# Moving the first expert chunk's SiLU and gating product into the tail of the second attention, on ScalarE and VectorE

A Trainium2 kernel in raw Bass, reviewed for correctness before it was run.

## The reference

~~~python
import numpy as np
import jax
import jax.numpy as jnp
def _softmax(x, axis=-1):
    return jax.nn.softmax(x, axis=axis)
def _gelu(x):
    return jax.nn.gelu(x, approximate=True)
def _silu(x):
    return jax.nn.silu(x)
def _sigmoid(x):
    return jax.nn.sigmoid(x)
def _layernorm(x, axis=-1, eps=1e-05):
    m = jnp.mean(x, axis=axis, keepdims=True)
    v = jnp.var(x, axis=axis, keepdims=True)
    return (x - m) / jnp.sqrt(v + eps)
def _scatter_add(tgt, idx, src, axis=0):
    return tgt.at[idx].add(src)
def _segment_sum(src, seg, n):
    return jax.ops.segment_sum(src, seg, n)
kernel_name = 'mk_flamingo_gated_d2_seqx_r8_311dfb'
def setup_inputs(seed: int=0):
    np.random.seed(seed)
    _w = jnp.asarray
    def _rec_inputs():
        import jax
        import jax.numpy as jnp
        _rk = jax.random.key(seed)
        x = 7.22e-05 + 1 * jax.random.normal(jax.random.fold_in(_rk, 1), (4, 512, 128), jnp.float32)
        _lenS = 512 - jax.random.randint(jax.random.fold_in(_rk, 7), (4,), 0, max(1, 512 // 4) + 1, jnp.int32)
        _lenS2 = 32 - jax.random.randint(jax.random.fold_in(_rk, 8), (4,), 0, max(1, 32 // 4) + 1, jnp.int32)
        _ctx_768P = jax.random.normal(jax.random.fold_in(_rk, 11), (4, 16, 96), jnp.float32)
        _ctx_768c = jax.random.dirichlet(jax.random.fold_in(_rk, 511), 0.3 * jnp.ones((16,), jnp.float32), (4, 32))
        _ctx_768t = jnp.einsum('bsk,bkd->bsd', _ctx_768c, _ctx_768P)
        _ctx_768t = _ctx_768t * jax.lax.rsqrt(jnp.mean(jnp.square(_ctx_768t)) + 1e-12) * 0.953939
        ctx_768 = 2.09791e-05 + 1.00001 * (_ctx_768t + 0.3 * jax.random.normal(jax.random.fold_in(_rk, 611), (4, 32, 96), jnp.float32))
        _validS = jnp.arange(512)[None, :] < _lenS[:, None]
        _validS2 = jnp.arange(32)[None, :] < _lenS2[:, None]
        _causal = jnp.tril(jnp.ones((512, 512), dtype=bool))
        mask_BxS2_bf1 = jnp.ones((4, 32), dtype=bool)
        _g = jax.random.normal(jax.random.fold_in(_rk, 9001), (2, 2), jnp.float32)
        _g = jnp.sign(_g) * jnp.maximum(jnp.abs(_g), 1.0) + (_g == 0) * 1.0
        g_xattn = _g[0]
        g_ffn = _g[1]
        return (x, ctx_768, mask_BxS2_bf1, g_xattn, g_ffn)
    x, ctx_768, mask_BxS2_bf1, g_xattn, g_ffn = _rec_inputs()
    def _L0_xattn_setup():
        import jax, jax.numpy as jnp
        import numpy as np
        HEADS = 8
        DIM_HEAD = 64
        SCALE = DIM_HEAD ** (-0.5)
        key = jax.random.key(seed)
        ks = jax.random.split(key, 7)
        b, n, m = (4, 256, 128)
        qd, cd, inner = (128, 96, HEADS * DIM_HEAD)
        s = lambda fan_in: 1.0 / np.sqrt(fan_in)
        return {'x': jax.random.normal(ks[0], (b, n, qd), jnp.float32), 'context': jax.random.normal(ks[1], (b, m, cd), jnp.float32), 'Wq': jax.random.normal(ks[2], (qd, inner), jnp.float32) * s(qd), 'Wk': jax.random.normal(ks[3], (cd, inner), jnp.float32) * s(cd), 'Wv': jax.random.normal(ks[4], (cd, inner), jnp.float32) * s(cd), 'Wout': jax.random.normal(ks[5], (inner, qd), jnp.float32) * s(inner), 'bout': jax.random.normal(ks[6], (qd,), jnp.float32) * 0.01}
    _L0_xattn_all = _L0_xattn_setup()
    _L0_xattn_in = {k: v for k, v in _L0_xattn_all.items() if k in ('Wq', 'Wk', 'Wv', 'Wout', 'bout')}
    del _L0_xattn_all
    def _L0_ffn_setup():
        import jax, jax.numpy as jnp
        import numpy as np
        B, T, D = (1, 256, 128)
        E, DFF = (8, 512)
        def _gating(logits):
            S, num_e = logits.shape
            gates = jax.nn.softmax(logits.astype(jnp.float32), axis=1)
            idx1 = jnp.argmax(gates, axis=1)
            mask1 = jax.nn.one_hot(idx1, num_e, dtype=jnp.int32)
            logits_ex1 = jnp.where(mask1.astype(bool), -jnp.inf, logits)
            idx2 = jnp.argmax(logits_ex1, axis=1)
            mask2 = jax.nn.one_hot(idx2, num_e, dtype=jnp.int32)
            loc1 = jnp.cumsum(mask1, axis=0) - 1
            loc2 = jnp.cumsum(mask2, axis=0) - 1 + jnp.sum(mask1, axis=0, keepdims=True)
            loc1_s = jnp.sum(loc1 * mask1, axis=1)
            loc2_s = jnp.sum(loc2 * mask2, axis=1)
            g1 = jnp.sum(gates * mask1, axis=1)
            g2 = jnp.sum(gates * mask2, axis=1)
            denom = jnp.maximum(g1 + g2, jnp.finfo(jnp.float32).eps)
            g1, g2 = (g1 / denom, g2 / denom)
            cap = S
            loc1_sc = jax.nn.one_hot(loc1_s, cap, dtype=jnp.float32)
            loc2_sc = jax.nn.one_hot(loc2_s, cap, dtype=jnp.float32)
            combine = (g1[:, None] * mask1)[:, :, None] * loc1_sc[:, None, :] + (g2[:, None] * mask2)[:, :, None] * loc2_sc[:, None, :]
            dispatch_mask = combine != 0
            return (combine.astype(logits.dtype), dispatch_mask)
        key = jax.random.key(seed)
        k1, k2, k3, k4 = jax.random.split(key, 4)
        x = jax.random.normal(k1, (B, T, D), dtype=jnp.float32)
        Wg = jax.random.normal(k2, (D, E), dtype=jnp.float32) * (1.0 / np.sqrt(D))
        w1 = jax.random.normal(k3, (D, DFF), dtype=jnp.float32) * (1.0 / np.sqrt(D))
        w2 = jax.random.normal(k4, (DFF, D), dtype=jnp.float32) * (1.0 / np.sqrt(DFF))
        return {'x': x, 'Wg': Wg, 'w1': w1, 'w2': w2}
    _L0_ffn_all = _L0_ffn_setup()
    _L0_ffn_in = {k: v for k, v in _L0_ffn_all.items() if k in ('Wg', 'w1', 'w2')}
    del _L0_ffn_all
    def _L1_xattn_setup():
        import jax, jax.numpy as jnp
        import numpy as np
        DIM = 128
        CTX_DIM = 96
        HEADS = 16
        key = jax.random.key(seed)
        ks = jax.random.split(key, 7)
        B, N, M = (4, 512, 32)
        x = jax.random.normal(ks[0], (B, N, DIM), dtype=jnp.float32)
        context = jax.random.normal(ks[1], (B, M, CTX_DIM), dtype=jnp.float32)
        context_mask = jnp.ones((B, M), dtype=bool)
        s_d = 1.0 / np.sqrt(DIM)
        s_c = 1.0 / np.sqrt(CTX_DIM)
        Wq = jax.random.normal(ks[2], (DIM, DIM), dtype=jnp.float32) * s_d
        Wk = jax.random.normal(ks[3], (CTX_DIM, DIM), dtype=jnp.float32) * s_c
        Wv = jax.random.normal(ks[4], (CTX_DIM, DIM), dtype=jnp.float32) * s_c
        Wo = jax.random.normal(ks[5], (DIM, DIM), dtype=jnp.float32) * s_d
        return {'x': x, 'context': context, 'context_mask': context_mask, 'Wq': Wq, 'Wk': Wk, 'Wv': Wv, 'Wo': Wo}
    _L1_xattn_all = _L1_xattn_setup()
    _L1_xattn_in = {k: v for k, v in _L1_xattn_all.items() if k in ('Wq', 'Wk', 'Wv', 'Wo')}
    del _L1_xattn_all
    def _L1_ffn_setup():
        import jax, jax.numpy as jnp
        import numpy as np
        E, K = (8, 4)
        B, S, D = (4, 128, 128)
        H = D * 2 * 4 // 3
        def _swiglu(u, w1, w2, w3):
            h = jnp.einsum('...d,hd->...h', u, w1)
            v = jnp.einsum('...d,hd->...h', u, w2)
            return jnp.einsum('...h,dh->...d', jax.nn.sigmoid(h) * h * v, w3)
        key = jax.random.key(seed)
        ks = jax.random.split(key, 9)
        std = 0.02
        return {'x': jax.random.normal(ks[0], (B, S, D), jnp.float32), 'Wg': jax.random.normal(ks[1], (E, D), jnp.float32) * std, 'routing_bias': jnp.zeros((E,), jnp.float32), 'W1': jax.random.normal(ks[2], (E, H, D), jnp.float32) * std, 'W2': jax.random.normal(ks[3], (E, H, D), jnp.float32) * std, 'W3': jax.random.normal(ks[4], (E, D, H), jnp.float32) * std, 'Ws1': jax.random.normal(ks[5], (H, D), jnp.float32) * std, 'Ws2': jax.random.normal(ks[6], (H, D), jnp.float32) * std, 'Ws3': jax.random.normal(ks[7], (D, H), jnp.float32) * std}
    _L1_ffn_all = _L1_ffn_setup()
    _L1_ffn_in = {k: v for k, v in _L1_ffn_all.items() if k in ('Wg', 'routing_bias', 'W1', 'W2', 'W3', 'Ws1', 'Ws2', 'Ws3')}
    del _L1_ffn_all
    return {'x': x, 'ctx_768': ctx_768, 'mask_BxS2_bf1': mask_BxS2_bf1, 'g_xattn': g_xattn, 'g_ffn': g_ffn, 'L0_xattn_Wq': _L0_xattn_in['Wq'], 'L0_xattn_Wk': _L0_xattn_in['Wk'], 'L0_xattn_Wv': _L0_xattn_in['Wv'], 'L0_xattn_Wout': _L0_xattn_in['Wout'], 'L0_xattn_bout': _L0_xattn_in['bout'], 'L0_ffn_Wg': _L0_ffn_in['Wg'], 'L0_ffn_w1': _L0_ffn_in['w1'], 'L0_ffn_w2': _L0_ffn_in['w2'], 'L1_xattn_Wq': _L1_xattn_in['Wq'], 'L1_xattn_Wk': _L1_xattn_in['Wk'], 'L1_xattn_Wv': _L1_xattn_in['Wv'], 'L1_xattn_Wo': _L1_xattn_in['Wo'], 'L1_ffn_Wg': _L1_ffn_in['Wg'], 'L1_ffn_routing_bias': _L1_ffn_in['routing_bias'], 'L1_ffn_W1': _L1_ffn_in['W1'], 'L1_ffn_W2': _L1_ffn_in['W2'], 'L1_ffn_W3': _L1_ffn_in['W3'], 'L1_ffn_Ws1': _L1_ffn_in['Ws1'], 'L1_ffn_Ws2': _L1_ffn_in['Ws2'], 'L1_ffn_Ws3': _L1_ffn_in['Ws3']}
def reference(x, ctx_768, mask_BxS2_bf1, g_xattn, g_ffn, L0_xattn_Wq, L0_xattn_Wk, L0_xattn_Wv, L0_xattn_Wout, L0_xattn_bout, L0_ffn_Wg, L0_ffn_w1, L0_ffn_w2, L1_xattn_Wq, L1_xattn_Wk, L1_xattn_Wv, L1_xattn_Wo, L1_ffn_Wg, L1_ffn_routing_bias, L1_ffn_W1, L1_ffn_W2, L1_ffn_W3, L1_ffn_Ws1, L1_ffn_Ws2, L1_ffn_Ws3):
    import jax
    import jax.numpy as jnp
    def _L0_xattn_ref(x, context, Wq, Wk, Wv, Wout, bout):
        import jax, jax.numpy as jnp
        import numpy as np
        HEADS = 8
        DIM_HEAD = 64
        SCALE = DIM_HEAD ** (-0.5)
        b, n, _ = x.shape
        m = context.shape[1]
        q = (x @ Wq).reshape(b, n, HEADS, DIM_HEAD)
        k = (context @ Wk).reshape(b, m, HEADS, DIM_HEAD)
        v = (context @ Wv).reshape(b, m, HEADS, DIM_HEAD)
        sim = jnp.einsum('bihd,bjhd->bhij', q, k) * SCALE
        attn = jax.nn.softmax(sim, axis=-1)
        out = jnp.einsum('bhij,bjhd->bihd', attn, v).reshape(b, n, HEADS * DIM_HEAD)
        return out @ Wout + bout
    def _L0_ffn_ref(x, Wg, w1, w2):
        import jax, jax.numpy as jnp
        import numpy as np
        B, T, D = (1, 256, 128)
        E, DFF = (8, 512)
        def _gating(logits):
            S, num_e = logits.shape
            gates = jax.nn.softmax(logits.astype(jnp.float32), axis=1)
            idx1 = jnp.argmax(gates, axis=1)
            mask1 = jax.nn.one_hot(idx1, num_e, dtype=jnp.int32)
            logits_ex1 = jnp.where(mask1.astype(bool), -jnp.inf, logits)
            idx2 = jnp.argmax(logits_ex1, axis=1)
            mask2 = jax.nn.one_hot(idx2, num_e, dtype=jnp.int32)
            loc1 = jnp.cumsum(mask1, axis=0) - 1
            loc2 = jnp.cumsum(mask2, axis=0) - 1 + jnp.sum(mask1, axis=0, keepdims=True)
            loc1_s = jnp.sum(loc1 * mask1, axis=1)
            loc2_s = jnp.sum(loc2 * mask2, axis=1)
            g1 = jnp.sum(gates * mask1, axis=1)
            g2 = jnp.sum(gates * mask2, axis=1)
            denom = jnp.maximum(g1 + g2, jnp.finfo(jnp.float32).eps)
            g1, g2 = (g1 / denom, g2 / denom)
            cap = S
            loc1_sc = jax.nn.one_hot(loc1_s, cap, dtype=jnp.float32)
            loc2_sc = jax.nn.one_hot(loc2_s, cap, dtype=jnp.float32)
            combine = (g1[:, None] * mask1)[:, :, None] * loc1_sc[:, None, :] + (g2[:, None] * mask2)[:, :, None] * loc2_sc[:, None, :]
            dispatch_mask = combine != 0
            return (combine.astype(logits.dtype), dispatch_mask)
        d_model = x.shape[2]
        xs = x.reshape(-1, d_model)
        logits = xs @ Wg
        combine, dispatch_mask = _gating(logits)
        dispatched = jnp.einsum('sec,sm->ecm', dispatch_mask.astype(jnp.float32), xs)
        expert_out = jax.nn.relu(dispatched @ w1) @ w2
        out = jnp.einsum('sec,ecm->sm', combine, expert_out)
        return out.reshape(x.shape)
    def _L1_xattn_ref(x, context, context_mask, Wq, Wk, Wv, Wo):
        import jax, jax.numpy as jnp
        import numpy as np
        DIM = 128
        CTX_DIM = 96
        HEADS = 16
        B, N, _ = x.shape
        M = context.shape[1]
        hd = DIM // HEADS
        scale = hd ** (-0.5)
        q = (x @ Wq).reshape(B, N, HEADS, hd).transpose(0, 2, 1, 3)
        k = (context @ Wk).reshape(B, M, HEADS, hd).transpose(0, 2, 1, 3)
        v = (context @ Wv).reshape(B, M, HEADS, hd).transpose(0, 2, 1, 3)
        scores = jnp.einsum('bhid,bhjd->bhij', q, k) * scale
        max_neg = -jnp.finfo(scores.dtype).max
        scores = jnp.where(context_mask[:, None, None, :], scores, max_neg)
        attn = jax.nn.softmax(scores, axis=-1)
        out = jnp.einsum('bhij,bhjd->bhid', attn, v)
        out = out.transpose(0, 2, 1, 3).reshape(B, N, DIM)
        return out @ Wo
    def _L1_ffn_ref(x, Wg, routing_bias, W1, W2, W3, Ws1, Ws2, Ws3):
        import jax, jax.numpy as jnp
        import numpy as np
        E, K = (8, 4)
        B, S, D = (4, 128, 128)
        H = D * 2 * 4 // 3
        def _swiglu(u, w1, w2, w3):
            h = jnp.einsum('...d,hd->...h', u, w1)
            v = jnp.einsum('...d,hd->...h', u, w2)
            return jnp.einsum('...h,dh->...d', jax.nn.sigmoid(h) * h * v, w3)
        gate = jnp.einsum('bsd,ed->bse', x, Wg) + routing_bias
        _, top_idx = jax.lax.top_k(gate, K)
        mask = jax.nn.one_hot(top_idx, E, dtype=gate.dtype).sum(-2)
        masked_gate = jnp.where(mask > 0, gate, -jnp.inf)
        probs = jax.nn.softmax(masked_gate, axis=-1)
        weights = probs * mask
        out = _swiglu(x, Ws1, Ws2, Ws3)
        h1 = jnp.einsum('bsd,ehd->ebsh', x, W1)
        h2 = jnp.einsum('bsd,ehd->ebsh', x, W2)
        eo = jnp.einsum('ebsh,edh->ebsd', jax.nn.sigmoid(h1) * h1 * h2, W3)
        out = out + jnp.einsum('ebsd,bse->bsd', eo, weights)
        return out
    x = x + jnp.tanh(g_xattn[0]) * _L0_xattn_ref(_layernorm(x, axis=-1), ctx_768, L0_xattn_Wq, L0_xattn_Wk, L0_xattn_Wv, L0_xattn_Wout, L0_xattn_bout)
    x = x + jnp.tanh(g_ffn[0]) * _L0_ffn_ref(_layernorm(x, axis=-1), L0_ffn_Wg, L0_ffn_w1, L0_ffn_w2)
    x = x + jnp.tanh(g_xattn[1]) * _L1_xattn_ref(_layernorm(x, axis=-1), ctx_768, mask_BxS2_bf1, L1_xattn_Wq, L1_xattn_Wk, L1_xattn_Wv, L1_xattn_Wo)
    x = x + jnp.tanh(g_ffn[1]) * _L1_ffn_ref(_layernorm(x, axis=-1), L1_ffn_Wg, L1_ffn_routing_bias, L1_ffn_W1, L1_ffn_W2, L1_ffn_W3, L1_ffn_Ws1, L1_ffn_Ws2, L1_ffn_Ws3)
    return x
_drawn_inputs = setup_inputs
def setup_inputs(seed=0):
    import zlib
    import numpy as np
    out = dict(_drawn_inputs(seed))
    spreads = {'g_ffn': (-1.0, 0.6), 'L1_ffn_routing_bias': (0.0, 0.8)}
    factors = {'L0_xattn_bout': 7.86,
     'L0_ffn_Wg': 8.0,
     'L1_ffn_Wg': 8.0,
     'L1_ffn_W1': 8.0,
     'L1_ffn_W2': 8.0,
     'L1_ffn_W3': 8.0,
     'L1_ffn_Ws1': 8.0,
     'L1_ffn_Ws2': 8.0,
     'L1_ffn_Ws3': 8.0}
    for name, (base, spread) in spreads.items():
        noise = np.random.default_rng([zlib.crc32(name.encode()), seed]).standard_normal(out[name].shape)
        drawn = base * np.exp(spread * noise) if base else spread * noise
        out[name] = jnp.asarray(drawn.astype(out[name].dtype))
    for name, factor in factors.items():
        out[name] = (out[name] * factor).astype(out[name].dtype)
    return out
~~~

## The kernel before

This version passed the check below.

Parts that the change does not touch are left out, as marked.

~~~python
import concourse.bass as bass
from concourse import mybir
from contextlib import ExitStack
ROWS, D = 128, 128
UNITS, TILES = 4, 16
PER_UNIT = TILES // UNITS
UTOK = ROWS * PER_UNIT
KEYS, CTX = 32, 96
HEADS = (8, 16)
HEAD_DIM = (64, 8)
DFF0 = 512
CH0 = DFF0 // ROWS
EXPERTS = 8
HID = D * 2 * 4 // 3
FULL = HID // ROWS
REST = HID - FULL * ROWS
PACK = ROWS // EXPERTS
PACKED = REST // PACK
ENDS = REST - PACKED * PACK
NG = FULL * (1 + EXPERTS) + PACKED + 1
FIRST_GATED = FULL
GATED = NG - FIRST_GATED
CCOLS = 3 * ROWS
PER_LOAD = 3
LOADS = NG // PER_LOAD
assert EXPERTS * ENDS + REST <= ROWS and NG % PER_LOAD == 0
FF0COLS = DFF0 + CH0 * D + EXPERTS + ROWS
EPS = 1e-5
F32_EPS = 1.1920928955078125e-07
LOWEST_BF16 = -3.3895313892515355e38
def flamingo_kernel(nc, x, ctx_wk0, wv0, wq0t, wo0, wkv1, square_w, small, bout, mask, ff0, ew,
                    gate_scratch, out):
    f32, f32r, bf16 = mybir.dt.float32, mybir.dt.float32r, mybir.dt.bfloat16
    ALU, ACT, AX = mybir.AluOpType, mybir.ActivationFunctionType, mybir.AxisListType
    ctx = ExitStack()
    with ctx:
        def sb(name, shape, dt=f32):
            return ctx.enter_context(nc.sbuf_tensor(name, shape, dt))
        def sem(name):
            return ctx.enter_context(nc.semaphore(name))
        X = sb("X", [ROWS, TILES, D])
# ... lines 42 to 46 left out
        GH = [sb(f"g{i}_hi", [ROWS, UNITS, HEADS[i] * KEYS], f32r) for i in range(2)]
        GL = [sb(f"g{i}_lo", [ROWS, UNITS, HEADS[i] * KEYS], f32r) for i in range(2)]
        VW = [sb(f"vw{i}", [ROWS, UNITS * HEADS[i] // 4, D]) for i in range(2)]
# ... lines 50 to 57 left out
        SC = [arena[:, UTOK * i:UTOK * (i + 1)] for i in range(6)]
        PTS = arena[:, 6 * UTOK:14 * UTOK].rearrange("p (i c n) -> p i c n", i=2, c=4)
# ... lines 60 to 64 left out
        KB = arena[:, 0:UNITS * UTOK].rearrange("p (u n) -> p u n", u=UNITS)
        VB = VW[1][:].rearrange("p (u c) n -> p u (c n)", u=UNITS)
        PT = [PTS[:, t // 4, t % 4].rearrange("p (c n) -> p c n", c=4) for t in range(8)]
        raw = [ew_raw[:, 0], ew_raw[:, 1]] + [arena[:, 6 * UTOK + n * PER_LOAD * CCOLS:6 * UTOK + (n + 1) * PER_LOAD * CCOLS]
                                              for n in range(3)]
        RAW_OF = (0, 1, 0, 2, 3, 4, 1, 0, 2)
        silu = arena[:, 0:3 * UTOK].rearrange("p (i n) -> p i n", i=3)
        act = arena[:, 3 * UTOK:6 * UTOK].rearrange("p (i n) -> p i n", i=3)
        acc = arena[:, 6 * UTOK:7 * UTOK]
        free0 = [t for v in (GH[0][:].bitcast(f32), GL[0][:].bitcast(f32))
# ... lines 75 to 78 left out
        WB_PACKED, WB_LAST = EXPERTS, EXPERTS + 1
# ... lines 80 to 112 left out
        BANK = [ctx.enter_context(nc.psum_tensor(f"bank{i}", [ROWS, 512], f32)) for i in range(8)]
        XT, AUX, OT, OB = BANK[0], BANK[1], BANK[6], BANK[7]
# ... lines 115 to 137 left out
        p_norm = [sem(f"probs{i}_norm") for i in range(2)]
        pt_ps = [sem(f"probsT{i}_ps") for i in range(2)]
        pt_sb = [sem(f"probsT{i}_sb") for i in range(2)]
        o_ps = [sem(f"out{s}_ps") for s in range(4)]
# ... lines 142 to 150 left out
        wb_in = [sem(f"wb_in{i}") for i in range(EXPERTS + 2)]
        h_ps, v_ps, silu_done, act_done = sem("h_ps"), sem("v_ps"), sem("silu_done"), sem("act_done")
        act_hi, act_lo = sem("act_hi_done"), sem("act_lo_done")
        act_gated, sum_sb, last_slot = sem("act_gated"), sem("sum_sb"), sem("last_slot_free")
# ... lines 155 to 159 left out
        LAG_EXP, LAG_SUM, LAG_NORM, LAG_PT, LAG_AV, LAG_RES = 1, 1, 2, 3, 4, 5
        STEPS = TILES + LAG_RES
        TAIL_GLT, TAIL_GLT_SB, TAIL_GL, TAIL_EXP, TAIL_WT = 15, 16, 16, 17, 18
        TAIL_GATES = {17: (0, 1, 2), 18: (3, 4, 5, 6, 7)}
        HBANK = BANK[2:5]
        def unit_ends(t):
            return 0 <= t < TILES and t % PER_UNIT == PER_UNIT - 1
        AHEAD, SUM_AT, BACK_AT, RES_AT, EDGE = 3, 2, 1, 4, 5
        UP = BANK[2:6]
        def hbank(j):
            return UP[2 * j % 4]
        def vbank(j):
            return UP[(2 * j + 1) % 4]
        def gates_of(c):
# ... lines 174 to 176 left out
        P_STATS, P_AGGR, P_VAR, P_RSTD, P_NORM, P_XT, P_HI, P_LO = 5, 6, 7, 7, 9, 8, 12, 12
        P_GLT, P_GLT_SB, P_GL, P_EXP, P_WT, P_WT_SB = 10, 14, 12, 17, 18, 22
        GATE_STEPS = (15, 16, 16, 17, 17, 18, 19, 20)
        CHAIN = 12
# ... lines 181 to 228 left out
        def _(pool):
# ... lines 230 to 251 left out
            def attention(i):
                nh = HEADS[i]
                for s in range(TILES + LAG_NORM):
                    t = s - LAG_NORM
                    if t >= 0:
                        pool.wait_ge(p_rec[i], t + 1)
                        v = heads_of(SC[t % 6][:, 0:nh * KEYS], nh)
                        nc.gpsimd.tensor_tensor(v, v, srec[:, t % 6, 0:nh, None].to_broadcast([ROWS, nh, KEYS]),
                                                ALU.mult).then_inc(p_norm[i], 1)
                    if s < TILES:
                        pool.wait_ge(s_max[i], s + 1)
                        v = heads_of(SC[s % 6][:, 0:nh * KEYS], nh)
                        nc.gpsimd.tensor_tensor(v, v, smax[:, s % 6, 0:nh, None].to_broadcast([ROWS, nh, KEYS]),
                                                ALU.subtract).then_inc(s_sub[i], 1)
                        if s % PER_UNIT == 1 and 2 * i * UNITS + s // PER_UNIT + 2 <= 3 * UNITS:
                            inverse_std(2 * i * UNITS + s // PER_UNIT + 2)
                    if i == 0 and s in (6, 8, 10, 12):
                        split_low_0(s // 2 - 3)
            def spread(dst, n, u):
                nc.gpsimd.tensor_tensor(
                    heads_of(dst[:, u, :], HEADS[1]),
                    kv1[:, n, None, u * KEYS:(u + 1) * KEYS].to_broadcast([D, HEADS[1], KEYS]),
                    hm_sb[:, :, None].to_broadcast([D, HEADS[1], KEYS]), ALU.mult).then_inc(kvb_done, 1)
            inverse_std(0)
            inverse_std(1)
            attention(0)
            pool.wait_ge(kv1_done, 1)
            pool.wait_ge(in_square, 16)
            pool.wait_ge(pt_ps[0], TILES)
            for u in range(UNITS):
                spread(KB, 0, u)
# ... lines 283 to 287 left out
            def experts(u, j0, j1):
                for j in range(j0, j1):
                    c, r = j % NG, j % 3
                    if c >= FIRST_GATED:
                        n, rows = gates_of(c)
                        pool.wait_ge(act_done, u * NG + (j + 1))
                        if c == FIRST_GATED or gates_of(c - 1)[0] != n:
                            pool.wait_ge(wb_in[n], u * 16 + (j // NG + 1) * 16)
                        nc.gpsimd.tensor_tensor(act[0:rows, r, :], act[0:rows, r, :], wb[n][0:rows, :],
                                                ALU.mult).then_inc(act_gated, 1)
                    if j == P_RSTD and not isinstance(u, int):
                        pool.wait_ge(ln_var, u + (3 * UNITS + 2))
                        nc.gpsimd.tensor_tensor(rstd[:, 0, :], ve[:, 0, :], mhalf[:], ALU.pow).then_inc(ln_rstd, 1)
# ... lines 301 to 305 left out
        def _(act_e):
# ... lines 307 to 323 left out
                if k == PER_UNIT - 1:
                    last.then_inc(xn_done, 1)
            def transposed_high(q):
                act_e.wait_ge(xt_ps, q + 1)
                nc.scalar.activation(xth[:, xt(q % UNITS)], XT[:], ACT.Copy).then_inc(xt_hi, 1)
            def gate_weights_out(n):
                act_e.wait_ge(wT_ps, n + 1)
                if not isinstance(n, int):
                    act_e.wait_ge(w_out, n * 16)
                nc.scalar.activation(wT, AUX[0:EXPERTS, :], ACT.Copy).then_inc(wT_sb, 1)
            def gate_exp(n):
                act_e.wait_ge(top_sub, n + 1)
                nc.scalar.activation(ge[:], gq[:], ACT.Exp).then_inc(top_exp, 1)
            def gate_logits_out(n):
                act_e.wait_ge(glT_ps, n + 1)
                nc.scalar.activation(glT, AUX[0:EXPERTS, :], ACT.Copy).then_inc(glT_sb, 1)
            def attention(i):
                nh = HEADS[i]
                nch = nh // 4
                scale = float(HEAD_DIM[i]) ** -0.5
                for s in range(TILES + LAG_PT):
                    if s < TILES:
                        act_e.wait_ge(s_ps[i], s + 1)
                        if s >= 6:
                            act_e.wait_ge(pt_ps[i], s - 5)
                        nc.scalar.activation(SC[s % 6][:, 0:nh * KEYS], BANK[2 + s % 2][:, 0:nh * KEYS],
                                             ACT.Copy).then_inc(s_sb[i], 1)
                        if s == 2 if i == 0 and s < PER_UNIT else s % PER_UNIT == 1:
                            transposed_high(2 * i * UNITS + s // PER_UNIT + 1)
                    if i == 1 and s < 3:
                        ffn_tail(UNITS - 1, s)
                    t = s - LAG_EXP
                    if 0 <= t < TILES:
                        act_e.wait_ge(s_sub[i], t + 1)
                        nc.scalar.activation(SC[t % 6][:, 0:nh * KEYS], SC[t % 6][:, 0:nh * KEYS], ACT.Exp,
                                             scale=scale).then_inc(p_exp[i], 1)
                    t = s - LAG_PT
                    if t >= 0:
                        act_e.wait_ge(pt_ps[i], t + 1)
                        if t >= 8:
                            act_e.wait_ge(o_ps[2 * i], t - 7)
                        nc.scalar.activation(PT[t % 8][:, 0:nch, :],
                                             BANK[4 + t % 2][:, 0:nch * ROWS].rearrange("p (c n) -> p c n", c=nch),
                                             ACT.Copy).then_inc(pt_sb[i], 1)
                    q = 2 * i * UNITS + s // PER_UNIT + 2
                    if s < TILES and s % PER_UNIT in (2, 3) and q <= 3 * UNITS:
                        normalise(q, (0, 1) if s % PER_UNIT == 2 else (2, 3))
                    if i == 0:
                        if s == 0:
                            normalise(1)
                        if s in (2, 3):
                            vw0_out(s - 2)
                        if s == 4:
                            act_e.wait_ge(in_small, 48)
                            nc.scalar.activation(tg[:], gains, ACT.Tanh).then_inc(tanh_done, 1)
                        if s in (5, TILES + 1):
                            round_high(s // TILES)
                    if i == 1 and s == TAIL_GLT_SB:
                        gate_logits_out(0)
                    if i == 1 and s == TAIL_EXP:
                        gate_exp(0)
            def vw0_out(half):
                act_e.wait_ge(vw_ps[0], half + 1)
                nc.scalar.activation(VW[0][:, 4 * half:4 * half + 4, :],
                                     (AUX, BANK[5])[half][:].rearrange("p (c n) -> p c n", c=4),
                                     ACT.Copy).then_inc(vw_sb[0], 1)
            def ffn_tail(u, part):
                if part == 0:
                    act_e.wait_ge(g_ps[1], u + 1)
                    nc.scalar.activation(GH[1][:, u, :], BANK[5][:], ACT.Copy).then_inc(g_hi[1], 1)
                if part == 2:
                    act_e.wait_ge(vw_ps[1], u + 1)
                    nc.scalar.activation(VW[1][:, 4 * u:4 * u + 4, :], BANK[5][:].rearrange("p (c n) -> p c n", c=4),
                                         ACT.Copy).then_inc(vw_sb[1], 1)
                if part == 1:
                    act_e.wait_ge(o_ps[1], u + 1)
                    if u >= 1:
                        act_e.wait_ge(b_ps[1], u)
                    nc.scalar.activation(oT[:], OT[:], ACT.Copy).then_inc(o1_sb, 1)
            act_e.wait_ge(k0_ps, 1)
            nc.scalar.activation(kT0, BANK[2][:].rearrange("p (h n) -> p h n", h=4), ACT.Copy).then_inc(k0_sb, 1)
            act_e.wait_ge(kv1_ps, 1)
            nc.scalar.activation(kv1[:], BANK[3][:, 0:2 * ROWS].rearrange("p (i n) -> p i n", i=2),
                                 ACT.Copy).then_inc(kv1_done, 1)
            normalise(0)
            act_e.wait_ge(g_ps[0], 1)
            for n in range(2):
                nc.scalar.activation(
                    GH[0][:].rearrange("p b (h i j) -> p b h i j", h=4, i=2)[:, :, :, n, :],
                    BANK[6 + n][:].rearrange("p (h b j) -> p b h j", h=4, b=UNITS), ACT.Copy).then_inc(g_hi[0], 1)
            transposed_high(0)
            attention(0)
            for u in range(UNITS):
                for c in range(CH0):
                    g = u * CH0 + c
                    act_e.wait_ge(h0_ps, g + 1)
                    nc.scalar.activation(acth[:, g % 3, :], HBANK[g % 3][:], ACT.Relu).then_inc(h0_hi, 1)
                    if c < 3 and u:
                        ffn_tail(u - 1, c)
                    if c == 2:
                        transposed_high(UNITS + u + 1)
                    if c in (0, 3) and u * 2 + 2 + c // 3 <= LOADS:
                        round_high(u * 2 + 2 + c // 3)
                act_e.wait_ge(gate_sub, u + 1)
                nc.scalar.activation(ge[:], gq[:], ACT.Exp).then_inc(gate_exped, 1)
                normalise(UNITS + u + 2)
            attention(1)
            gate_weights_out(0)
            def high(u, j):
                if j % NG < FIRST_GATED:
                    act_e.wait_ge(act_done, u * NG + (j + 1))
                else:
                    act_e.wait_ge(act_gated, u * GATED + (j // NG * GATED + j % NG - FIRST_GATED + 1))
                nc.scalar.activation(acth[:, j % 3, :], act[:, j % 3, :], ACT.Copy).then_inc(act_hi, 1)
            def sum_out(u):
                act_e.wait_ge(o_ps[3], u + 1)
                nc.scalar.activation(acc, OT[:], ACT.Copy).then_inc(sum_sb, 1)
            def experts(u, j0, j1):
                for j in range(j0, j1):
                    act_e.wait_ge(h_ps, u * NG + (j + 1))
                    nc.scalar.activation(silu[:, j % 3, :], hbank(j)[:], ACT.Silu).then_inc(silu_done, 1)
                    if j == NG + SUM_AT:
                        sum_out(u)
                    if j >= 1:
                        high(u, j - 1)
                    if not isinstance(u, int):
                        if j == P_HI:
                            act_e.wait_ge(xt_ps, u + (3 * UNITS + 2))
                            nc.scalar.activation(xth[:, bass.ds((u + 1) * UTOK, UTOK)], XT[:], ACT.Copy
                                                 ).then_inc(xt_hi, 1)
                        if j == P_GLT_SB:
                            gate_logits_out(u + 1)
                        if j == P_EXP:
                            gate_exp(u + 1)
                        if j == P_WT_SB:
                            gate_weights_out(u + 1)
            experts(0, 0, EDGE)
            with act_e.Fori(0, UNITS - 1) as u:
                experts(u, EDGE, NG + EDGE)
            experts(UNITS - 1, EDGE, NG)
            act_e.wait_ge(last_slot, 1)
            high(UNITS - 1, NG - 1)
            sum_out(UNITS - 1)
        @block.vector
        def _(dve):
            count = [0]
            def link(ins):
                count[0] += 1
                ins.then_inc(gate_step, 1)
                dve.wait_ge(gate_step, count[0])
            def norm_stats(q):
                s, u = divmod(q, UNITS)
                if s == 0:
                    dve.wait_ge(in_x[u], 16)
                else:
                    dve.wait_ge(x_new[s - 1], u + 1)
                if q >= 2:
# ... lines 481 to 492 left out
            def norm_scale(q):
                dve.wait_ge(ln_inv, q + 1)
                nc.vector.scalar_tensor_tensor(nmr[:, q % 2, :], mv[:, q % 2, :, 0], -1.0, rstd[:, q % 2, :],
                                               ALU.mult, ALU.mult).then_inc(ln_rstd, 1)
            def spread(col, n=EXPERTS):
                return col.to_broadcast([ROWS, PER_UNIT, n])
            def top_two(u, part):
# ... lines 500 to 513 left out
                if part == 2:
                    link(nc.vector.tensor_tensor(g4[:, 3, :], g4[:, 1, :], g4[:, 2, :], ALU.mult))
                    link(nc.vector.tensor_scalar(g4[:, 4, :], g4[:, 3, :], F32_EPS, None, ALU.max))
                if part == 3:
                    link(nc.vector.reciprocal(g4[:, 5, :], g4[:, 4, :]))
                    link(nc.vector.scalar_tensor_tensor(w0[:, u % 2, :], g4[:, 3, :], tg[:, 2:3], g4[:, 5, :],
                                                        ALU.mult, ALU.mult))
            def weighted_residual(u):
                dve.wait_ge(b_ps[1], u + 1)
                for k in range(PER_UNIT):
                    xk = X[:, u * PER_UNIT + k, :]
                    last = nc.vector.scalar_tensor_tensor(xk, OB[:, k * ROWS:(k + 1) * ROWS], w0[:, u % 2, k:k + 1],
                                                          xk, ALU.mult, ALU.add)
                last.then_inc(x_new[1], 1)
            def ffn_tail(u, c):
# ... lines 529 to 532 left out
                top_two(u, 1 + c)
                if c == 2:
                    weighted_residual(u)
            def transposed_low(q):
                dve.wait_ge(xt_hi, q + 1)
                nc.vector.tensor_tensor(xtl[:, xt(q % UNITS)], XT[:], xth[:, xt(q % UNITS)].bitcast(f32),
                                        ALU.subtract).then_inc(xt_lo, 1)
            def attention(i):
                nh = HEADS[i]
                for s in range(STEPS):
                    q = 2 * i * UNITS + s // PER_UNIT + 1
                    norm_here = s < TILES and s % PER_UNIT == 1 and q + 1 <= 3 * UNITS
                    if s < TILES:
                        dve.wait_ge(s_sb[i], s + 1)
                        if i == 1 and s < 6:
                            dve.wait_ge(p_norm[0], TILES)
                        nc.vector.reduce_max(smax[:, s % 6, 0:nh], heads_of(SC[s % 6][:, 0:nh * KEYS], nh),
                                             AX.X).then_inc(s_max[i], 1)
                    if norm_here:
                        norm_aggregate(q + 1)
                    if s < TILES and s % PER_UNIT == 2 and q + 1 <= 3 * UNITS:
                        norm_scale(q + 1)
                    t = s - LAG_SUM
                    if 0 <= t < TILES:
                        dve.wait_ge(p_exp[i], t + 1)
                        nc.vector.reduce_sum(ssum[:, t % 6, 0:nh], heads_of(SC[t % 6][:, 0:nh * KEYS], nh),
                                             AX.X).then_inc(p_sum[i], 1)
                    if norm_here:
                        norm_variance(q + 1)
                    if 0 <= t < TILES:
                        dve.wait_ge(p_sum[i], t + 1)
                        nc.vector.reciprocal(srec[:, t % 6, 0:nh], ssum[:, t % 6, 0:nh]).then_inc(p_rec[i], 1)
                    if s < TILES and s % PER_UNIT == 2:
                        transposed_low(q)
                    if i == 1 and s < 3:
                        ffn_tail(UNITS - 1, s)
                    t = s - LAG_RES
                    if unit_ends(t):
                        residual(2 * i, t // PER_UNIT)
                    if s < TILES and s % PER_UNIT == 0 and q + 1 <= 3 * UNITS:
                        norm_stats(q + 1)
                    if i == 1:
                        for part in TAIL_GATES.get(s, ()):
                            top_four(0, part)
            def top_four(n, part):
                def linked(ins, at):
                    ins.then_inc(chain, 1)
                    dve.wait_ge(chain, n * CHAIN + at)
                if part == 0:
                    dve.wait_ge(gl_ps, n + 1)
                    v = XT[:, 0:PER_UNIT * EXPERTS].rearrange("p (k e) -> p k e", k=PER_UNIT)
                    linked(nc.vector.tensor_tensor(gl[:], v, b1_sb[:, None, :].to_broadcast([ROWS, PER_UNIT, EXPERTS]),
                                                   ALU.add), 1)
                if part == 1:
                    for k in range(PER_UNIT):
                        last = nc.vector.max(gs[:, k, :], gl[:, k, :])
                    linked(last, 2)
                if part == 2:
                    linked(nc.vector.tensor_tensor(gq[:], gl[:], spread(gs[:, :, 0:1]), ALU.subtract), 3)
                    nc.vector.tensor_tensor(gt[:], gl[:], spread(gs[:, :, 3:4]), ALU.is_gt).then_inc(top_sub, 1)
                    dve.wait_ge(top_sub, n + 1)
                if part == 3:
                    linked(nc.vector.tensor_tensor(gp[:], gl[:], spread(gs[:, :, 3:4]), ALU.is_equal), 4)
                    linked(nc.vector.reduce_sum(g4[:, 0, :], gt[:], AX.X), 5)
                if part == 4:
                    linked(nc.vector.tensor_tensor_scan(gr[:].rearrange("p k e -> p (k e)"),
                                                        go[:].rearrange("p k e -> p (k e)"),
                                                        gp[:].rearrange("p k e -> p (k e)"), 0.0, ALU.mult, ALU.add), 6)
                    linked(nc.vector.tensor_tensor(gr[:], gr[:], spread(g4[:, 0, :, None]), ALU.add), 7)
                if part == 5:
                    linked(nc.vector.scalar_tensor_tensor(gr[:], gr[:], 4.0, gp[:], ALU.is_le, ALU.mult), 8)
                    linked(nc.vector.tensor_tensor(gt[:], gt[:], gr[:], ALU.add), 9)
                if part == 6:
                    dve.wait_ge(top_exp, n + 1)
                    linked(nc.vector.tensor_tensor(gp[:], ge[:], gt[:], ALU.mult), 10)
                    linked(nc.vector.reduce_sum(g4[:, 1, :], gp[:], AX.X), 11)
                if part == 7:
                    linked(nc.vector.reciprocal(g4[:, 2, :], g4[:, 1, :]), 12)
                    if not isinstance(n, int):
                        dve.wait_ge(wT_ps, n)
                    nc.vector.tensor_tensor(gw[:], gp[:], spread(g4[:, 2, :, None]), ALU.mult).then_inc(w1_done, 1)
            def residual(s, u):
                xu = X[:, u * PER_UNIT:(u + 1) * PER_UNIT, :]
                dve.wait_ge(o_ps[s], (u + 1) * PER_UNIT)
                dve.wait_ge(tanh_done, 1)
                nc.vector.scalar_tensor_tensor(xu, BANK[6 + u % 2][:].rearrange("p (k d) -> p k d", k=PER_UNIT),
                                               tg[:, s // 2:s // 2 + 1], xu, ALU.mult, ALU.add).then_inc(x_new[s], 1)
            for q in (0, 1):
                norm_stats(q)
                norm_aggregate(q)
                norm_variance(q)
            norm_scale(0)
            norm_scale(1)
            for n in range(2):
                dve.wait_ge(g_hi[0], n + 1)
                v = GL[0][:].rearrange("p b (h i j) -> p b h i j", h=4, i=2)[:, :, :, n, :]
                w = GH[0][:].bitcast(f32).rearrange("p b (h i j) -> p b h i j", h=4, i=2)[:, :, :, n, :]
                nc.vector.tensor_tensor(v, BANK[6 + n][:].rearrange("p (h b j) -> p b h j", h=4, b=UNITS), w,
                                        ALU.subtract).then_inc(g_lo[0], 1)
            transposed_low(0)
            dve.wait_ge(v0_ps, 1)
            nc.vector.tensor_copy(vT0, BANK[4][:].rearrange("p (h n) -> p h n", h=4)).then_inc(v0_sb, 1)
            attention(0)
            dve.wait_ge(in_small, 48)
            nc.vector.tensor_scalar(mask_b[:], mask_i[:], 1.0, -LOWEST_BF16, ALU.subtract,
                                    ALU.mult).then_inc(mask_done, 1)
            norm_stats(UNITS + 2)
            for u in range(UNITS):
                for c in range(CH0):
                    g = u * CH0 + c
                    dve.wait_ge(h0_hi, g + 1)
                    nc.vector.scalar_tensor_tensor(actl[:, g % 3, :], HBANK[g % 3][:], 0.0,
                                                   acth[:, g % 3, :].bitcast(f32), ALU.max,
                                                   ALU.subtract).then_inc(h0_lo, 1)
                    if c == 0:
                        norm_aggregate(UNITS + u + 2)
                    if c < 3 and u:
                        ffn_tail(u - 1, c)
                    if c == 0:
                        norm_variance(UNITS + u + 2)
                    if c == 1:
                        norm_scale(UNITS + u + 2)
                    if c == 2:
                        transposed_low(UNITS + u + 1)
                        top_two(u, 0)
                    if c == CH0 - 1 and u < UNITS - 1:
                        norm_stats(UNITS + u + 3)
            attention(1)
            def prepare(n, j):
                if j == P_STATS:
                    dve.wait_ge(x_new[2], UNITS)
                    for k in range(PER_UNIT):
                        last = nc.vector.bn_stats(stats[:, k, :], X[:, bass.ds(n * PER_UNIT + k, 1), :])
                    last.then_inc(ln_step, 1)
                if j == P_AGGR:
                    for k in range(PER_UNIT):
                        last = nc.vector.bn_aggr(mv[:, 0, k, :], stats[:, k, :])
                    last.then_inc(ln_step, 1)
                if j == P_VAR:
                    dve.wait_ge(ln_step, n * 2 + (6 * UNITS + 2))
                    nc.vector.tensor_scalar(ve[:, 0, :], mv[:, 0, :, 1], EPS, None, ALU.add).then_inc(ln_var, 1)
                if j in (P_NORM, P_NORM + 1):
                    dve.wait_ge(ln_rstd, n + (3 * UNITS + 1))
                    for k in (0, 1) if j == P_NORM else (2, 3):
                        last = nc.vector.tensor_scalar(xn[:, 0, k, :], X[:, bass.ds(n * PER_UNIT + k, 1), :],
                                                       mv[:, 0, k, 0:1], rstd[:, 0, k:k + 1],
                                                       ALU.subtract, ALU.mult)
                    if j == P_NORM + 1:
                        last.then_inc(xn_done, 1)
                if j == P_LO:
                    dve.wait_ge(xt_hi, n + (3 * UNITS + 1))
                    xs = bass.ds(n * UTOK, UTOK)
                    nc.vector.tensor_tensor(xtl[:, xs], XT[:], xth[:, xs].bitcast(f32), ALU.subtract).then_inc(xt_lo, 1)
                for part, at in enumerate(GATE_STEPS):
                    if j == at:
                        top_four(n, part)
            def expert_residual(u):
                dve.wait_ge(b_ps[3], u + 1)
                xu = X[:, bass.ds(u * PER_UNIT, PER_UNIT), :]
                nc.vector.scalar_tensor_tensor(xu, OB[:].rearrange("p (k d) -> p k d", k=PER_UNIT), tg[:, 3:4], xu,
                                               ALU.mult, ALU.add).then_inc(x_new[3], 1)
            def experts(u, j0, j1):
                for j in range(j0, j1):
                    dve.wait_ge(v_ps, u * NG + (j + 1))
                    dve.wait_ge(silu_done, u * NG + (j + 1))
                    if j >= 3:
                        dve.wait_ge(act_lo, u * NG + (j - 2))
                    if j == P_AGGR and not isinstance(u, int):
                        dve.wait_ge(ln_step, u * 2 + (6 * UNITS + 3))
                    nc.vector.tensor_tensor(act[:, j % 3, :], silu[:, j % 3, :], vbank(j)[:],
                                            ALU.mult).then_inc(act_done, 1)
                    if j == NG + RES_AT:
                        expert_residual(u)
                    if not isinstance(u, int):
                        prepare(u + 1, j)
                    if j >= 1:
                        low(u, j - 1)
            def low(u, j):
                dve.wait_ge(act_hi, u * NG + (j + 1))
                nc.vector.tensor_tensor(actl[:, j % 3, :], act[:, j % 3, :], acth[:, j % 3, :].bitcast(f32),
                                        ALU.subtract).then_inc(act_lo, 1)
            experts(0, 0, EDGE)
            with dve.Fori(0, UNITS - 1) as u:
                experts(u, EDGE, NG + EDGE)
            experts(UNITS - 1, EDGE, NG)
            low(UNITS - 1, NG - 1)
            expert_residual(UNITS - 1)
        @block.tensor
        def _(pe):
            def product(out_, hi_lo, moving):
                (h, l), (mh, ml) = hi_lo, moving
                nc.tensor.matmul(out_, h, mh, start=True, stop=False)
                nc.tensor.matmul(out_, h, ml, start=False, stop=False)
                return nc.tensor.matmul(out_, l, mh, start=False, stop=True)
            def transpose_x(q):
                pe.wait_ge(xn_done, q + 1)
                if q >= 1:
                    pe.wait_ge(xt_lo, q)
                for k in range(PER_UNIT):
                    last = nc.tensor.transpose(XT[:, k * ROWS:(k + 1) * ROWS], xn[:, q % 2, k, :], ident)
                last.then_inc(xt_ps, 1)
            def transpose_back(u):
                pe.wait_ge(o1_sb, u + 1)
                if u >= 1:
                    pe.wait_ge(x_new[1], u)
                else:
                    pe.wait_ge(x_new[0], UNITS)
# ... lines 740 to 743 left out
            def attention(i, begin_next):
                nh = HEADS[i]
                nch, cols = nh // 4, nh * KEYS
                for s in range(TILES + LAG_AV):
                    if s < TILES:
# ... lines 749 to 765 left out
                        last.then_inc(s_ps[i], 1)
                    t = s - LAG_PT
                    if t in (0, 1):
                        pe.wait_ge(vw_sb[i], t + 1 if i == 0 else UNITS)
                    if 0 <= t < TILES:
# ... lines 771 to 773 left out
                        for c in range(nch):
                            last = nc.tensor.transpose(BANK[4 + t % 2][:, c * ROWS:(c + 1) * ROWS],
                                                       SC[t % 6][:, c * ROWS:(c + 1) * ROWS], ident)
                        last.then_inc(pt_ps[i], 1)
                    t = s - LAG_AV
                    if 0 <= t < TILES:
                        u, k = divmod(t, PER_UNIT)
                        pe.wait_ge(pt_sb[i], t + 1)
                        if k == 0 and u >= 2:
                            pe.wait_ge(x_new[2 * i], u - 1)
                        elif t == 0 and i == 1:
                            pe.wait_ge(x_new[1], UNITS)
                        o = BANK[6 + u % 2][:, k * ROWS:(k + 1) * ROWS]
                        if i == 0:
                            nc.tensor.matmul(o, ones_f[:], bo_sb[:], start=True, stop=False)
                        for c in range(nch):
                            last = nc.tensor.matmul(o, PT[t % 8][:, c, :], VW[i][:, u * nch + c, :],
                                                    start=(i == 1 and c == 0), stop=(c == nch - 1))
                        last.then_inc(o_ps[2 * i], 1)
                    begin_next(s)
                    if s < TILES and (s == 1 if i == 0 and s < PER_UNIT else s % PER_UNIT == 0):
                        transpose_x(2 * i * UNITS + s // PER_UNIT + 1)
            def make_kv0(w, bank, done):
# ... lines 797 to 901 left out
            def up(u, j):
                c = j % NG
                tok = bass.ds((u + j // NG) * UTOK, UTOK)
                xs = (xth[:, tok], xtl[:, tok])
                if isinstance(u, int) and u == 0 and j == 0:
                    pe.wait_ge(raw_split, 1 + LOADS)
                    pe.wait_ge(xt_lo, 3 * UNITS + 1)
                    pe.wait_ge(s_sb[1], TILES)
                if isinstance(u, int) and u == 0 and j == 1:
                    pe.wait_ge(pt_sb[1], TILES)
                if j == NG:
                    pe.wait_ge(xt_lo, u + (3 * UNITS + 2))
                if not (isinstance(u, int) and u == 0 and j < 2):
                    pe.wait_ge(act_done, u * NG + (j - 1))
                for k, (bank, done) in enumerate(((hbank(j), h_ps), (vbank(j), v_ps))):
                    w = slice(k * ROWS, (k + 1) * ROWS)
                    product(bank[:], (ewh[:, c, w], ewl[:, c, w]), xs).then_inc(done, 1)
            def down(u, j):
                c, r = j % NG, j % 3
                pe.wait_ge(act_lo, u * NG + (j + 1))
                if j == P_GL and not isinstance(u, int):
                    pe.wait_ge(glT_sb, u + 2)
                if j == NG:
# ... lines 925 to 931 left out
                if c == NG - 1:
                    last.then_inc(o_ps[3], 1)
                elif isinstance(u, int) and u == UNITS - 1 and j == NG - 4:
                    last.then_inc(last_slot, 1)
            def experts(u, j0, j1, last_up):
# ... lines 937 to 1000 left out
def kernel(**inputs):
# ... lines 1002 to 1044 left out
    args = {k: nc.dram_tensor(k + "_dram", v.shape, mybir.dt.from_np(v.dtype), kind="ExternalInput").ap()
            for k, v in arrays.items()}
    scratch = nc.dram_tensor("gate_scratch", (UNITS * EXPERTS, UTOK), mybir.dt.float32, kind="Internal").ap()
    out = nc.dram_tensor("out_dram", (UNITS, ROWS, PER_UNIT, D), mybir.dt.float32, kind="ExternalOutput").ap()
# ... lines 1049 to 1053 left out
~~~

## The change

The change starts the elementwise work of the expert phase earlier. ScalarE computes the SiLU of unit 0, chunk 0 in the last step of the second attention, ahead of the last probability-transpose copy. VectorE multiplies it by the value projection in its own last attention step, ahead of the last residual. Two helpers, `silu_of` and `activation`, hold the shared code, and both `experts` loops skip chunk 0 because it is already done.

~~~diff
--- before.py
+++ after.py
@@ -356,8 +356,10 @@
                     if 0 <= t < TILES:
                         act_e.wait_ge(s_sub[i], t + 1)
                         nc.scalar.activation(SC[t % 6][:, 0:nh * KEYS], SC[t % 6][:, 0:nh * KEYS], ACT.Exp,
                                              scale=scale).then_inc(p_exp[i], 1)
+                    if i == 1 and s == TILES + LAG_PT - 1:
+                        silu_of(0, 0)
                     t = s - LAG_PT
                     if t >= 0:
                         act_e.wait_ge(pt_ps[i], t + 1)
                         if t >= 8:
@@ -381,8 +383,11 @@
                     if i == 1 and s == TAIL_GLT_SB:
                         gate_logits_out(0)
                     if i == 1 and s == TAIL_EXP:
                         gate_exp(0)
+            def silu_of(u, j):
+                act_e.wait_ge(h_ps, u * NG + (j + 1))
+                nc.scalar.activation(silu[:, j % 3, :], hbank(j)[:], ACT.Silu).then_inc(silu_done, 1)
             def vw0_out(half):
                 act_e.wait_ge(vw_ps[0], half + 1)
                 nc.scalar.activation(VW[0][:, 4 * half:4 * half + 4, :],
                                      (AUX, BANK[5])[half][:].rearrange("p (c n) -> p c n", c=4),
@@ -439,10 +444,10 @@
                 act_e.wait_ge(o_ps[3], u + 1)
                 nc.scalar.activation(acc, OT[:], ACT.Copy).then_inc(sum_sb, 1)
             def experts(u, j0, j1):
                 for j in range(j0, j1):
-                    act_e.wait_ge(h_ps, u * NG + (j + 1))
-                    nc.scalar.activation(silu[:, j % 3, :], hbank(j)[:], ACT.Silu).then_inc(silu_done, 1)
+                    if j >= 1:
+                        silu_of(u, j)
                     if j == NG + SUM_AT:
                         sum_out(u)
                     if j >= 1:
                         high(u, j - 1)
@@ -565,8 +570,11 @@
                     if s < TILES and s % PER_UNIT == 2:
                         transposed_low(q)
                     if i == 1 and s < 3:
                         ffn_tail(UNITS - 1, s)
+                    if i == 1 and s == STEPS - 1:
+                        dve.wait_ge(pt_ps[1], TILES)
+                        activation(0, 0)
                     t = s - LAG_RES
                     if unit_ends(t):
                         residual(2 * i, t // PER_UNIT)
                     if s < TILES and s % PER_UNIT == 0 and q + 1 <= 3 * UNITS:
@@ -616,8 +624,13 @@
                 dve.wait_ge(o_ps[s], (u + 1) * PER_UNIT)
                 dve.wait_ge(tanh_done, 1)
                 nc.vector.scalar_tensor_tensor(xu, BANK[6 + u % 2][:].rearrange("p (k d) -> p k d", k=PER_UNIT),
                                                tg[:, s // 2:s // 2 + 1], xu, ALU.mult, ALU.add).then_inc(x_new[s], 1)
+            def activation(u, j):
+                dve.wait_ge(v_ps, u * NG + (j + 1))
+                dve.wait_ge(silu_done, u * NG + (j + 1))
+                nc.vector.tensor_tensor(act[:, j % 3, :], silu[:, j % 3, :], vbank(j)[:],
+                                        ALU.mult).then_inc(act_done, 1)
             for q in (0, 1):
                 norm_stats(q)
                 norm_aggregate(q)
                 norm_variance(q)
@@ -692,16 +705,14 @@
                 nc.vector.scalar_tensor_tensor(xu, OB[:].rearrange("p (k d) -> p k d", k=PER_UNIT), tg[:, 3:4], xu,
                                                ALU.mult, ALU.add).then_inc(x_new[3], 1)
             def experts(u, j0, j1):
                 for j in range(j0, j1):
-                    dve.wait_ge(v_ps, u * NG + (j + 1))
-                    dve.wait_ge(silu_done, u * NG + (j + 1))
                     if j >= 3:
                         dve.wait_ge(act_lo, u * NG + (j - 2))
                     if j == P_AGGR and not isinstance(u, int):
                         dve.wait_ge(ln_step, u * 2 + (6 * UNITS + 3))
-                    nc.vector.tensor_tensor(act[:, j % 3, :], silu[:, j % 3, :], vbank(j)[:],
-                                            ALU.mult).then_inc(act_done, 1)
+                    if j >= 1:
+                        activation(u, j)
                     if j == NG + RES_AT:
                         expert_residual(u)
                     if not isinstance(u, int):
                         prepare(u + 1, j)
~~~

## The check

The check is the build for the chip, then a run in the instruction-level simulator with its race detector on. The run must end, and the outputs must be finite and agree with the reference within bounds. The ways it can end:

A. it passes
B. a data race: two accesses to the same memory (SBUF, PSUM or DRAM) that nothing orders, a PSUM bank conflict among them
C. a semaphore race: a wait that different increments can meet, or an increment or clear that is not ordered with a wait and can change what the wait sees
D. deadlock or hang: instructions wait on each other for ever, whether the build finds the cycle, the simulator stops, or the run times out
E. NaN or inf turns up in an output or on the way
F. wrong values: finite, but they differ from the reference by more than the check allows
G. a read of memory that was never written or still holds another tile's data, or an access out of bounds
H. the build refuses the kernel: no space, an operand or instruction that the hardware rules do not allow, or a check of the builder such as low-precision accumulation
I. the chip stops the program with an error

## The review, before the run

**Wait cycle through ScalarE (least trusted place).** `silu_of(0, 0)` now runs at `s == TILES + LAG_PT - 1`, which is 18, and waits for `h_ps >= 1`. Only after it does ScalarE copy tile 15, which brings `pt_sb[1]` to 16. TensorE waits for that 16 at its step 19 (`t = s - LAG_AV = 15`). So `up(0, 0)` must be issued by `begin_next(18)` at the latest. If it came after the attention loop, ScalarE and TensorE would wait on each other for ever.

The call to `up(0, 0)` is not among the visible lines, so its position is inferred.
- `up` waits for `s_sb[1]` at `j == 0` and for `pt_sb[1]` only at `j == 1`. After the loop both waits would be redundant, since step 19 already waited for `pt_sb[1] >= 16`.
- `begin_next(s)` exists to start the next phase inside the attention loop.
- The new `dve.wait_ge(pt_ps[1], TILES)` is needed only if `v_ps >= 1` can come before the transposes of tile 15.

All three point to an issue step of 18 or earlier.

**What `up(0, 0)` needs.**
- `s_sb[1] >= 16` comes from ScalarE step 15.
- `xt_lo >= 13` comes from VectorE step 14, where `q = 8 + 3 + 1 = 12`.
- `raw_split >= 9` follows `round_high(8)` in the first feed-forward phase.
- If the weight transpose (`TAIL_WT` = 18) precedes it, `w1_done` comes from VectorE step 18. That needs `gate_exp(0)` at ScalarE step 17, before the new wait.

None of these depends on ScalarE past the new wait.

**`silu[:, 0, :]` over `SC[0]`.** The last attention tile there is 12. Its last reader is the TensorE transpose that makes `pt_ps[1]` 13. ScalarE waited for `pt_ps[1] >= 15` at step 17, and the pool and VectorE uses are ordered before that transpose. Safe.

**`act[:, 0, :]` over `SC[3]`.** `act` starts at `3 * UTOK`, so its slot 0 is the buffer of tiles 3, 9 and 15. Tile 15 is read by the last transpose, and `dve.wait_ge(pt_ps[1], TILES)` orders the write after it. The pool's in-place normalise is ordered through `p_norm`. Safe.

**PSUM banks.** `hbank(0)` is `BANK[2]` and `vbank(0)` is `BANK[3]`. The score copies left both before `up(0, 0)`. ScalarE reads bank 2 after `h_ps`, and VectorE reads bank 3 after `v_ps`. TensorE meanwhile uses banks 4 and 5 for transposes and 6 and 7 for outputs. `up(0, 2)` rewrites banks 2 and 3 only after `act_done >= 1`, which implies `silu_done >= 1`. The Trainium skill's PSUM page makes any two engines on one bank and quadrant a collision; no such pair appears.

**Order that earlier increments used to imply.** `silu_done` 1 now precedes the tile 15 copy and `gate_weights_out(0)`. `act_done` 1 now precedes `residual(2, 3)`. `up(0, 1)`, which writes banks 4 and 5, has its own `pt_sb[1]` wait. `down(0, 0)` waits for `act_lo >= 1`, and VectorE issues that after the residual. `prepare` waits for `x_new[2] >= UNITS`. No consumer relied on the old order.

**VectorE progress.** At step 20 `activation(0, 0)` needs `pt_ps[1]`, `v_ps` and `silu_done`. None of them needs the later `residual(2, 3)`. TensorE's last output block needs `x_new[2] >= 2`, met at step 12.

**Counts.** Each semaphore keeps one increment per chunk and one incrementing engine. The `if j >= 1` guards skip only unit 0, chunk 0. The loop trips run `j` from 5 to `NG + 4` = 28, so `j == NG` is still executed for later units. `high` and `low` for chunk 0 stay at `j == 1`.

**Build and numerics.** Both helpers are defined before `attention(1)` is called. Operands, dtypes and arithmetic are the same, and each moved read waits for its producer.

Chances: A 87%, B 3%, C 1%, D 7%, E 0.5%, F 0.5%, G 0.5%, H 0.3%, I 0.2%.

Forecast: A

## The result

The version passed the check.

## Which parts matter

Each of these was run through the same check:

- the change without its part at lines 696 to 703 (from `dve.wait_ge(v_ps, u * NG + (j + 1))`) of the kernel before: failed with a data race ("PsumBankConflict: PSUM bank conflict (core 0): DVE READ(bank3) and the earlier PE WRITE(bank3) both use PSUM bank 3, partitions 0-31, and nothing orders them: the earlier instruction is PE instruction #631 and engine DVE is only synchronized with PE instructions through #619. Two engines may not access one 2048-byte PSUM bank within the same 32-partition quadrant at the same time, reads included and whether or not their bytes overlap (here partitions 0-127 on PE and 0-127 on DVE): the bank is one single-ported RAM per partition and the hardware does not ")

## Why

**ScalarE's new wait.** `silu_of(0, 0)` runs at ScalarE step 18, before that step's copy of tile 15. It waits for `h_ps >= 1`, and that increment comes from `up(0, 0)` through `product(bank[:], ...).then_inc(done, 1)`.

TensorE at step 19 waits `pe.wait_ge(pt_sb[i], t + 1)` with `t = 15`, that is for 16. ScalarE reaches 16 only after the SiLU. An `up(0, 0)` behind that TensorE wait would have stopped both engines. The run ended, so `up(0, 0)` stands before it in TensorE's program. The exact step is in lines left out and stays open.

**One increment per chunk.** `up(0, 2)` rewrites `BANK[2]` and `BANK[3]`, because `UP[2 * j % 4]` and `UP[(2 * j + 1) % 4]` repeat every two chunks. Its guard is `pe.wait_ge(act_done, u * NG + (j - 1))`, here `act_done >= 1`. That means "chunk 0 has been read" only if no read of chunk 0 comes after the first increment. The guard `if j >= 1:` around `activation(u, j)` keeps it so.

The run with VectorE's old loop body put back decides this. There chunk 0 is multiplied in the attention tail, which brings `act_done` to 1 and releases `up(0, 2)`. The loop then reads bank 3 a second time, and its waits, `v_ps >= 1` and `silu_done >= 1`, are already met. Nothing orders this read against the new matmuls. The tool reported "PSUM bank conflict (core 0): DVE READ(bank3) and the earlier PE WRITE(bank3) both use PSUM bank 3". The report names no chunk. The second read of chunk 0 against `up(0, 2)` is the first clash on bank 3 that the count gives. The extra increment would also release every later `up` one chunk early.

**The guard's exact form.** The dynamic loop runs `j` from `EDGE` = 5 to `NG + EDGE - 1` = 28, with `NG` = 24. Chunk 0 of units 1 to 3 is `j == NG`, and `j >= 1` keeps it. A guard on `j % NG` would skip it and leave `silu_done` and `act_done` short (not run).

**Arena reuse.** `silu[:, 0, :]` is `SC[0]`, last used by tile 12. At step 17 ScalarE waited `act_e.wait_ge(pt_ps[i], t + 1)` with `t = 14`, so 15 tiles had been transposed.

`act[:, 0, :]` is `SC[3]`, last used by tile 15. `dve.wait_ge(pt_ps[1], TILES)` orders that write. If `up(0, 0)` is issued at TensorE step 18, after that step's transposes, `v_ps >= 1` already implies the same order and the wait is redundant. If it is issued earlier, the wait is essential. No run leaves it out.

**The other banks.** `up(0, 1)` writes banks 4 and 5. It waits `pe.wait_ge(pt_sb[1], TILES)`, which follows ScalarE's copy of tile 15 out of bank 5.

**VectorE's last step.** `activation(0, 0)` stands before `residual(2, 3)`. The residual waits for `o_ps[2] >= 16`, which needs `pt_sb[1] = 16`, and ScalarE reaches that right after the SiLU. Neither the SiLU nor the last output matmuls need the residual, so there is no cycle.

## On a chip

Nothing shown is a run on a chip, so neither the speed of the earlier start nor the agreement there is settled. The Trainium skill's page "ScalarE: Activation LUTs" says that functions are evaluated from approximating tables and that a switch of table set costs about 2.7 µs; whether `ACT.Silu` and `ACT.Exp` share a set, and how the simulator computes them, is not shown.

## The review in hindsight

The forecast was right. It put the least trust in the wait of `silu_of(0, 0)` on `h_ps`, set before the tile 15 copy, and worked out that `up(0, 0)` must precede TensorE's step 19 wait.

That answer came from inference: "All three point to an issue step of 18 or earlier." The hints could not prove it, since redundant waits are legal and the call is among the lines left out. Holding 7% for D fitted that gap, and the run closed it.

The other deciding step was "`up(0, 2)` rewrites banks 2 and 3 only after `act_done >= 1`", joined with "Each semaphore keeps one increment per chunk". The run with VectorE's old loop body shows that these two belong together: a second read and increment for chunk 0 turns the same wait into a bank conflict. The review stated both but did not say that the bank argument depends on the count.

## What to carry to other kernels

When the first trip of a loop is moved ahead of the loop, check that the loop skips exactly that trip, on every engine that moved it. A trip done twice does more than repeat work: its extra increment can let a wait elsewhere pass early, and the buffer may be overwritten while the repeat still reads it.

When a wait is placed ahead of an older instruction on one engine, list what that instruction releases, and confirm that the awaited producer does not stand behind a wait for that release, directly or through another engine.
